# A change to a kernel

A Trainium2 kernel in Tile for eight cores. Each change is traced through the code before it is run; then its result is given, and at the end why.

## The inputs

From the reference program:

~~~python
kernel_name = 'mk_flamingo_gated_d1_seqx_r4_dae9aa'
~~~

The reference program's inputs, by name, type and shape, before any split over the cores:

~~~text
x: bfloat16 [64, 128, 256]
ctx_1024: bfloat16 [64, 128, 256]
mask_BxSxS2_ff1: bfloat16 [64, 128, 128]
g_xattn: bfloat16 [1]
g_ffn: bfloat16 [1]
L0_xattn_Wq: bfloat16 [256, 256]
L0_xattn_bq: bfloat16 [256]
L0_xattn_Wk: bfloat16 [256, 256]
L0_xattn_bk: bfloat16 [256]
L0_xattn_Wv: bfloat16 [256, 256]
L0_xattn_bv: bfloat16 [256]
L0_xattn_Wo: bfloat16 [256, 256]
L0_xattn_bo: bfloat16 [256]
L0_ffn_gate_w: bfloat16 [8, 256]
L0_ffn_w_gate: bfloat16 [8, 1024, 256]
L0_ffn_w_up: bfloat16 [8, 1024, 256]
L0_ffn_w_down: bfloat16 [8, 256, 1024]
~~~

## The kernel

This version passes the check below. Parts that the changes do not touch are left out, as marked.

~~~python
import bisect
import heapq
import numpy as np
from concourse import bass_isa, mybir
from concourse.replica_groups import get_cc_xor_peer_info
F32 = mybir.dt.float32
BF = mybir.dt.bfloat16
I32 = mybir.dt.int32
AF = mybir.ActivationFunctionType
OP = mybir.AluOpType
AX = mybir.AxisListType
ALL8 = ("core_a", "core_b", "hbm")
NB = 8
GB = 4
# ... lines 15 to 20 stand in the diff
        "ctx_1024": (ALL8, None, None),
        "mask_BxSxS2_ff1": (ALL8, None, None),
        "L0_ffn_w_gate": (ALL8, None, None),
        "L0_ffn_w_up": (ALL8, None, None),
        "L0_ffn_w_down": (ALL8, None, None),
    }
# ... lines 27 to 34 left out
class Plan:
# ... lines 36 to 39 left out
    def add(self, name, where, deps, fn, acq=(), rel=(), at=0.0, each=None):
        self.tasks[name] = dict(name=name, where=where, deps=list(deps), fn=fn, acq=acq, rel=rel, at=at, all=dict(each or {}), n=len(self.tasks))
    def ranks(self):
        T = self.tasks
# ... lines 44 to 61 left out
    def run(self, rank, only, hold):
        T, wire = self.tasks, self.WIRE
        free, slots = {}, dict(self.slots)
# ... lines 65 to 73 left out
        while events:
# ... lines 75 to 84 left out
            while i < len(avail):
# ... lines 86 to 114 left out
                for o in self.outs[n]:
                    miss[o] -= 1
                    if not miss[o]:
                        at = T[o]["at"]
                        for q in T[o]["deps"]:
                            fin, by = done[q]
                            at = max(at, fin + (0.0 if by == "P" and "P" in T[o]["where"] else wire))
# ... lines 122 to 131 left out
def kernel(tc, ins, outs):
    nc = tc.nc
    PE, DVE, ACT, POOL, SP = nc.tensor, nc.vector, nc.scalar, nc.gpsimd, nc.sync
# ... lines 135 to 142 left out
    ):
        def t(shape, dt, name):
            return big.tile(shape, dt, name=name)
# ... lines 146 to 149 left out
        def te(shape, dt, name):
            return early.tile(shape, dt, name=name)
        wnat = te([128, 3, 8, 256], BF, "wnat")
        xs = te([128, NB, 256], BF, "xs")
        xnT, cT, qEO, kT = {}, {}, {}, {}
        wT = te([128, 4, 2, 256], BF, "wT")
        cs = te([128, NB, 256], BF, "cs")
# ... lines 157 to 165 stand in the diff
        def wload(eng, i):
            nm = ("Wq", "Wk", "Wv", "Wo")[i]
            eng.dma_start(out=wproj[:, i], in_=ins["L0_xattn_" + nm][:, :].rearrange("(n p) d -> p n d", p=128))
        def bload(eng, dst, src, g):
            eng.dma_start(out=dst[:, g * GB:(g + 1) * GB], in_=src[g * GB:(g + 1) * GB].rearrange("b p d -> p b d"))
        def eload(eng, w):
            if w < 2:
                eng.dma_start(out=wnat[:, w], in_=ins[("L0_ffn_w_gate", "L0_ffn_w_up")[w]][0].rearrange("(n p) d -> p n d", p=128))
            else:
                eng.dma_start(out=wnat[:, 2].rearrange("p (a n) d -> p a (n d)", a=2),
                              in_=ins["L0_ffn_w_down"][0].rearrange("(a p) i -> p a i", p=128))
        for h in range(2):
            SP.dma_start(out=xs[:, 2 * h:2 * h + 2], in_=x_in[2 * h:2 * h + 2].rearrange("b p d -> p b d"))
        ACT.dma_start(out=cst[:], in_=table[:, :])
        wload(SP, 1)
# ... lines 181 to 187 stand in the diff
            bload(SP, mb, mask_in, 0)
            SP.dma_start(out=gg[:, 0:1], in_=ins["g_xattn"][:].partition_broadcast(128))
            SP.dma_start(out=gg[:, 1:2], in_=ins["g_ffn"][:].partition_broadcast(128))
            SP.dma_start(out=bvT[:], in_=ins["L0_xattn_bv"][:].rearrange("(c p) -> p c", p=128))
        eload(SP, 1)
        wload(SP, 3)
        SP.dma_start(out=bo_b[:], in_=ins["L0_xattn_bo"][:].partition_broadcast(128))
        bload(SP, xs, x_in, 1)
        bload(SP, cs, ctx_in, 1)
        bload(SP, mb, mask_in, 1)
        eload(SP, 2)
        SP.dma_start(out=gw, in_=ins["L0_ffn_gate_w"][:, :])
        order = tc.manual_schedule(engines={mybir.EngineType.DVE, mybir.EngineType.Activation, mybir.EngineType.PE, mybir.EngineType.Pool})
        order.__enter__()
        ident = t([128, 128], BF, "ident")
        identf = cst[:, 0:128]
        sE, sO = cst[:, 128:129], cst[:, 129:130]
        iota = cst[:, 130:162]
        ph = t([128, 8], F32, "ph")
        DVE.memset(ph[:], -0.5)
        neg = t([128, 1], F32, "neg")
        DVE.memset(neg[:], -1e9)
        euler = t([128, GB, 8], F32, "euler")
        DVE.memset(euler[:], float(np.exp(1.0)))
        va = te([128, NB, 16, 17], BF, "va")
        POOL.memset(va[:, :, :, 16:17], 1.0)
        warm = t([128, 1], F32, "warm")
# ... lines 215 to 222 stand in the diff
        wall = [t([128, 8, 2048], BF, f"wall{i}") for i in range(3)]
        xinT = [t([128, 2, E, GB * K], BF, f"xinT{g}") for g in range(NG)]
        GT = [t([128, E, 128], BF, f"GT{g}") for g in range(NG)]
        em = GT[1]
        gwT = t([128, 2, 8], BF, "gwT")
        rden = t([128, NB, 16], F32, "rden")
        xn2 = [wk.tile([128, GB, 256], BF, name=f"xn2_{g}", bufs=1) for g in range(NG)]
        xe = wk.tile([128, E, 256], BF, name="xe", bufs=1)
        L = {}
        wown = {}
        plan = Plan({"tr": 2, "mm": 2, "S": 2, "M": 4, "pt": 2, "at": 2, "aT": 1, "sg": 2})
        def task(name, where, deps, fn, acq=(), rel=(), at=0.0, each=None):
            plan.add(name, where, deps, fn, acq, rel, at, each)
        def trps():
            return psB.tile([128, 1024], BF, name="tr", tag="tr", bufs=2)
        def mmps():
            return psB.tile([128, 512], F32, name="mm", tag="mm", bufs=2)
        def trps_f():
            return psB.tile([128, 512], F32, name="tr", tag="tr", bufs=2)
        def copy(e, dst, src):
            if e == "D":
                DVE.tensor_copy(dst, src)
            else:
# ... lines 246 to 256 stand in the diff
                L["wp", w] = p = trps()
                for dk in range(2):
                    for ot in range(2):
                        PE.transpose(p[:, (dk * 2 + ot) * 128:(dk * 2 + ot + 1) * 128], wproj[:, w, ot, dk * 128:(dk + 1) * 128], ident[:])
            task(f"wt{w}", {"P": 0.43}, ["ident", f"W{w}"], f, acq=("tr",))
            def f(e, w=w):
                src = pair(L.pop(("wp", w))[:, 0:512])
                if w < 3:
                    copy(e, wT[:, w], src)
                else:
                    DVE.tensor_scalar(wT[:, 3], src, tg[:, 0:1], None, OP.mult)
            task(f"w{w}", {"D": 0.34, "A": 0.49} if w < 3 else {"D": 0.4}, [f"wt{w}"] + (["tanh"] if w == 3 else []), f, rel=("tr",))
        for g in range(NG):
            for h in range(2):
                b0 = g * GB + 2 * h
                def f(e, g=g, h=h, b0=b0):
                    L["mv", g, h] = mv = wk.tile([128, 2, 2], F32, name="mv1")
                    sts = [wk.tile([128, 6], F32, name=f"st1{i}") for i in range(2)]
                    for i in range(2):
                        DVE.bn_stats(sts[i][:], xs[:, b0 + i])
                    for i in range(2):
# ... lines 278 to 284 stand in the diff
                task(f"lp{g},{h}", {"G": 0.67}, [f"ln{g},{h}"], f)
                def f(e, g=g, h=h, b0=b0):
                    L["xn", g, h] = xn = early.tile([128, 2, 256], BF, name="xn1", tag="xn1", bufs=2)
                    mv, rs = L.pop(("mv", g, h)), L.pop(("rs", g, h))
                    for i in range(2):
                        DVE.tensor_scalar(xn[:, i], xs[:, b0 + i], mv[:, i, 0:1], rs[:, i:i + 1], OP.subtract, OP.mult)
                task(f"la{g},{h}", {"D": 0.52}, [f"lp{g},{h}"] + ([f"xt{g - 1},{h}"] if g else []) + ([f"la{g},0"] if h else []), f)
                def f(e, g=g, h=h):
                    src = L.pop(("xn", g, h))
                    L["tx", g, h] = p = trps()
                    for dk in range(2):
                        for i in range(2):
                            PE.transpose(p[:, dk * 256 + i * 128: dk * 256 + (i + 1) * 128], src[:, i, dk * 128:(dk + 1) * 128], ident[:])
                task(f"xt{g},{h}", {"P": 0.28 if g else 0.43}, [f"la{g},{h}", "ident"], f, acq=("tr",))
                def f(e, g=g, h=h):
                    if g not in xnT:
                        xnT[g] = early.tile([128, 2, 512], BF, name="xT", tag="xT", bufs=1)
                    copy(e, xnT[g][:, :, h * 256:(h + 1) * 256], pair(L.pop(("tx", g, h))[:, 0:512]))
                task(f"xT{g},{h}", {"D": 0.34, "A": 0.49}, [f"xt{g},{h}"] + (["q0,0p", "q0,1p"] if g else []), f, rel=("tr",))
                def f(e, g=g, h=h):
# ... lines 305 to 327 stand in the diff
                for dk in range(2):
                    for bl in range(GB):
                        PE.transpose(p[:, dk * 512 + bl * 128: dk * 512 + (bl + 1) * 128], src[:, bl, dk * 128:(dk + 1) * 128], ident[:])
            task(f"ct{g}", {"P": 0.55 if g else 0.86}, [f"c{g}", "ident"], f, acq=("tr",))
            def f(e, g=g):
                cT[g] = early.tile([128, 2, 512], BF, name="cT", tag="cT", bufs=1)
                copy(e, cT[g][:], pair(L.pop(("tc", g))[:]))
            task(f"cT{g}", {"D": 0.6, "A": 0.9}, [f"ct{g}"] + (["k0,0p", "k0,1p", "v0,0p", "v0,1p"] if g else []), f, rel=("tr",))
            for c in range(2):
                def f(e, g=g, c=c):
                    L["k", g, c] = p = mmps()
                    for dk in range(2):
                        PE.matmul(p[:], lhsT=wT[:, 1, dk, c * 128:(c + 1) * 128], rhs=cT[g][:, dk], start=dk == 0, stop=dk == 1)
                task(f"k{g},{c}p", {"P": 0.5 if g else 0.85}, [f"cT{g}", "w1"], f, acq=("mm",))
                def f(e, g=g, c=c):
                    if g not in kT:
                        kT[g] = early.tile([128, 2, 512], BF, name=f"kT{g}", tag=("kT", "wproj")[g], bufs=1)
                    p = L.pop(("k", g, c))
                    if e == "A":
                        ACT.activation(kT[g][:, c], p[:], AF.Identity, bias=bk_f[:, c:c + 1])
                    else:
                        DVE.tensor_scalar(kT[g][:, c], p[:], bk_f[:, c:c + 1], None, OP.add)
                task(f"k{g},{c}", {"A": 0.57, "D": 0.62}, [f"k{g},{c}p", "bias"] + (["wt3"] if g else []), f, rel=("mm",))
            for h in range(2):
                def f(e, g=g, h=h):
                    L["v", g, h] = p = mmps()
                    for bb in range(2):
# ... lines 355 to 379 stand in the diff
                PE.matmul(pb[:, 0:256], lhsT=bvT[:, dk:dk + 1].to_broadcast([128, 128]), rhs=wT[:, 3, dk], start=dk == 0, stop=dk == 1)
        task("browp", {"P": 0.3}, ["bv", "w3"], f, acq=("mm",))
        task("brow", {"D": 0.4}, ["browp", "bo", "tanh"],
             lambda e: DVE.scalar_tensor_tensor(brow[:], bo_b[:], tg[:, 0:1], L.pop("brow")[:, 0:256], OP.mult, OP.add), rel=("mm",))
        for b in range(NB):
            task(f"xb{b}", {"G": 0.63}, ["brow", "x1" if b >= GB else "x0b"], lambda e, b=b: POOL.tensor_tensor(xb[:, b], xs[:, b], brow[:], OP.add))
        def f(e):
            L["gw"] = p = trps()
            for dk in range(2):
                PE.transpose(p[:, dk * 8:(dk + 1) * 8], gw[:, dk * 128:(dk + 1) * 128], ident[0:8, 0:8])
        task("gwt", {"P": 0.1}, ["gw", "ident"], f, acq=("tr",))
        task("gwT", {"D": 0.1, "A": 0.1}, ["gwt"], lambda e: copy(e, gwT[:], pair(L.pop("gw")[:, 0:16])), rel=("tr",))
        col = tc.collective(replica_groups=groups, shared_outs=[w[:] for w in wall], sems=3)
        cc = col.__enter__()
        for w in range(3):
            for h in range(2):
                def f(e, w=w, h=h):
                    L["e", w, h] = p = trps()
                    for i in range(8):
                        if w < 2:
                            src = wnat[:, w, i, h * 128:(h + 1) * 128]
                        else:
# ... lines 402 to 408 stand in the diff
                    copy(e, wown[w][:, h * 1024:(h + 1) * 1024], L.pop(("e", w, h))[:])
# ... lines 410 to 416 stand in the diff
            g, bl = b // GB, b % GB
# ... lines 418 to 431 stand in the diff
                            L["pt", b] = early.tile([128, 4, 512], BF, name="pt", tag="pt", bufs=2)
                        else:
                            if b == 6:
                                L["ptx"] = early.tile([128, 3, 4, 512], BF, name="ptx", tag="wnat", bufs=1)
                            L["pt", b] = L["ptx"][:, b - 6]
# ... lines 437 to 443 stand in the diff
                    (DVE if e == "D" else POOL).tensor_tensor(p, p, em[:, b].unsqueeze(1).to_broadcast([128, 8, 128]), OP.mult)
                task(f"z{b},{h}", {"D": 0.6, "G": 2.4}, [f"p{b},{h}", f"mask{g}"], f)
            def f(e, b=b):
                pt = L.pop(("pt", b))
                L["o", b] = o = psB.tile([128, 16, 32], F32, name="mm", tag="mm", bufs=2)
                for j in range(4):
                    for c in range(2):
# ... lines 451 to 457 stand in the diff
                L["at", b] = at = wk.tile([128, 16, 16], BF, name="at")
                DVE.tensor_tensor(at[:], o[:, :, 0:16], rden[:, b].unsqueeze(2).to_broadcast([128, 16, 16]), OP.mult)
            task(f"a{b}", {"D": 0.34}, [f"ar{b}"], f, acq=("at",), rel=("mm",))
            def f(e, b=b):
                at = L.pop(("at", b))
# ... lines 463 to 469 stand in the diff
            task(f"aT{b}", {"D": 0.2, "A": 0.3}, [f"ta{b}"], f, acq=("aT",), rel=("tr",))
            def f(e, b=b):
                aT = L.pop(("aT", b))
                L["y", b] = p = mmps()
                for dk in range(2):
                    PE.matmul(p[:, 0:256], lhsT=aT[:, dk], rhs=wT[:, 3, dk], start=dk == 0, stop=dk == 1)
            task(f"y{b}", {"P": 0.27}, [f"aT{b}", "w3"], f, acq=("mm",), rel=("aT",))
            task(f"r{b}", {"D": 0.34}, [f"y{b}", f"xb{b}"],
                 lambda e, b=b: DVE.tensor_tensor(x1[:, b], L.pop(("y", b))[:, 0:256], xb[:, b], OP.add), rel=("mm",))
            def f(e, b=b):
                L["st2", b] = st = wk.tile([128, 6], F32, name="st2", bufs=2)
                DVE.bn_stats(st[:], x1[:, b])
            task(f"ls{b}", {"D": 0.34}, [f"r{b}"] + ([f"lv{b - 2}"] if b > 1 else []), f)
            def f(e, b=b):
                L["mv2", b] = mv = wk.tile([128, 2], F32, name="mv2", bufs=4)
                DVE.bn_aggr(mv[:], L.pop(("st2", b))[:])
            task(f"lv{b}", {"D": 0.08}, [f"ls{b}"] + ([f"lb{b - 4}"] if b > 3 else []), f)
            def f(e, b=b):
                L["ve2", b] = ve = wk.tile([128, 1], F32, name="ve2", bufs=4)
                DVE.tensor_scalar(ve[:], L["mv2", b][:, 1:2], 1e-5, None, OP.add)
            task(f"le{b}", {"D": 0.07}, [f"lv{b}"], f)
            def f(e, b=b):
                L["rs2", b] = rs = wk.tile([128, 1], F32, name="rs2", bufs=4)
                POOL.tensor_tensor(rs[:], L.pop(("ve2", b))[:], ph[:, 0:1], OP.pow)
            task(f"lq{b}", {"G": 0.51}, [f"le{b}"], f)
            task(f"lb{b}", {"D": 0.34, "G": 1.2}, [f"lq{b}"],
                 lambda e, b=b, g=g, bl=bl: (DVE if e == "D" else POOL).tensor_scalar(xn2[g][:, bl], x1[:, b], L.pop(("mv2", b))[:, 0:1], L.pop(("rs2", b))[:], OP.subtract, OP.mult))
            def f(e, b=b, g=g, bl=bl):
# ... lines 498 to 504 stand in the diff
                copy(e, L["x2T", g][:, :, bl], pair(L.pop(("tn", b))[:, 0:256]))
            task(f"xT2{b}", {"D": 0.2, "A": 0.3}, [f"tn{b}"] + (["lg0"] if g else []), f, rel=("tr",))
        onesf = t([128, 1], F32, "onesf")
        DVE.memset(onesf[:], 1.0)
        flag = t([1, 2], I32, "flag")
        def redo(g):
            sc = wk.tile([128, 512], F32, name="g_sc", tag="P", bufs=1)
            mx = wk.tile([128, 512], F32, name="g_mx", tag="Gt", bufs=1)
            pe = wk.tile([128, 512], BF, name="g_pe", tag="sg", bufs=2)
            at = wk.tile([128, 16, 16], BF, name="g_at", tag="w0", bufs=1)
            aT = wk.tile([128, 2, 128], BF, name="g_aT", tag="pm", bufs=1)
            rd = wk.tile([128, 4], F32, name="g_r", bufs=1)
            st = wk.tile([128, 6], F32, name="g_st", bufs=1)
# ... lines 518 to 525 stand in the diff
                    r = slice(32 * j, 32 * j + 32)
                    S = bank(F32)
                    PE.matmul(S[:], lhsT=mb[:, b], rhs=ident[:].unsqueeze(1).to_broadcast([128, 4, 128]), start=True, stop=False)
                    for c in range(2):
                        PE.matmul(S[:, c * 256:(c + 1) * 256], lhsT=kT[g][r, c, bl * 128:(bl + 1) * 128], rhs=qEO[g][r, c, bl], start=False, stop=c == 1)
                    DVE.tensor_copy(sc[:], S[:])
                    POOL.partition_all_reduce(mx[:], sc[:], 128, bass_isa.ReduceOp.max)
                    DVE.tensor_tensor(sc[:], sc[:], mx[:], OP.subtract)
                    ACT.activation(pe[:], sc[:], AF.Exp)
                    o = bank(F32)
                    for i, (c, par) in enumerate(((0, 0), (0, 1), (1, 0), (1, 1))):
                        PE.matmul(o[:, i * 32:i * 32 + 17], lhsT=pe[:, i * 128:(i + 1) * 128], rhs=va[:, b, 8 * c + 2 * j + par], start=True, stop=True)
                    ov = o[:, 0:128].rearrange("p (i d) -> p i d", i=4)
                    DVE.reciprocal(rd[:], ov[:, :, 16])
                    DVE.tensor_tensor(at[:].rearrange("p (c j q) d -> p j c q d", c=2, j=4)[:, j], ov[:, :, 0:16].rearrange("p (c q) d -> p c q d", c=2),
                                      rd[:].rearrange("p (c q) -> p c q", c=2).unsqueeze(3).to_broadcast([128, 2, 2, 16]), OP.mult)
# ... lines 542 to 561 left out
        for g in range(NG):
            def f(e, g=g):
                r = rden[:, g * GB:(g + 1) * GB].rearrange("p b h -> p (b h)")
                lo = wk.tile([128, GB * 16], F32, name="lo", tag="sel", bufs=1)
                DVE.tensor_scalar(lo[:], r, 1e-20, None, OP.is_ge)
                L["cnt", g] = cnt = wk.tile([128, 1], F32, name="cnt")
                DVE.scalar_tensor_tensor(lo[:], r, 1e20, lo[:], OP.is_le, OP.mult, accum_out=cnt[:])
            task(f"fa{g}", {"D": 0.4}, [f"a{g * GB + i}" for i in range(GB)], f)
            def f(e, g=g):
                L["fl", g] = p = mmps()
                PE.matmul(p[0:1, 0:1], lhsT=L.pop(("cnt", g))[:], rhs=onesf[:], start=True, stop=True)
            task(f"fb{g}", {"P": 0.15}, [f"fa{g}"], f, acq=("mm",))
            task(f"fc{g}", {"D": 0.1}, [f"fb{g}"], lambda e, g=g: DVE.tensor_copy(flag[:, g:g + 1], L.pop(("fl", g))[0:1, 0:1]), rel=("mm",))
            def f(e, g=g):
                good = nc.values_load(flag[0:1, g:g + 1], engines=(mybir.EngineType.PE, mybir.EngineType.DVE, mybir.EngineType.Activation, mybir.EngineType.Pool),
                                      min_val=0, max_val=128 * 64)
                with tc.If(good != 128 * 64, preferred_fallthrough_block=False):
                    redo(g)
            task(f"if{g}", {"none": 0.0}, [f"fc{g}"] + [f"xT2{g * GB + i}" for i in range(GB)] + (["gT0p"] + [f"ga0,{i}" for i in range(GB)] if g else []), f,
                 acq=("tr", "tr", "sg"), rel=("tr", "tr", "sg"), each={"P": 1.2, "D": 0.5, "A": 0.5, "G": 0.5, "wait": 1.2})
        for g in range(NG):
            def f(e, g=g):
                L["lg", g] = pl = mmps()
# ... lines 585 to 591 stand in the diff
                DVE.tensor_reduce(mx[:], lg, AX.X, OP.max)
                L["df", g] = df = wk.tile([128, GB, 8], F32, name="df", bufs=1)
                DVE.tensor_tensor(df[:], lg, mx[:].unsqueeze(2).to_broadcast([128, GB, 8]), OP.subtract)
            task(f"ra{g}", {"D": 0.35}, [f"lg{g}"], f, rel=("mm",))
            def f(e, g=g):
                L["ex", g] = ex = wk.tile([128, GB, 8], F32, name="ex", bufs=1)
                df = L.pop(("df", g))
                if g == 0:
                    ACT.activation(ex[:], df[:], AF.Exp)
                else:
                    POOL.tensor_tensor(ex[:], euler[:], df[:], OP.pow)
            task(f"rb{g}", {"A": 0.12} if g == 0 else {"G": 5.4}, [f"ra{g}"], f)
            def f(e, g=g):
                ex = L.pop(("ex", g))
                sm = wk.tile([128, GB], F32, name="sm")
                DVE.tensor_reduce(sm[:], ex[:], AX.X, OP.add)
# ... lines 608 to 612 left out
            def f(e, g=g):
                L["afg", g] = afg = wk.tile([128, GB * 8], BF, name="afg")
                POOL.tensor_scalar(afg[:], L["af", g][:].rearrange("p b e -> p (b e)"), tg[:, 1:2], None, OP.mult)
            task(f"rg{g}", {"G": 0.34}, [f"rc{g}", "tanh"], f)
            def f(e, g=g):
                L["pa", g] = pa = mmps()
                PE.transpose(pa[0:32, 0:128], L["af", g][:].rearrange("p b e -> p (b e)"), identf)
            task(f"rd{g}", {"P": 0.2}, [f"rc{g}"], f, acq=("mm",))
            def f(e, g=g):
                L["w0", g] = w0 = wk.tile([32, 128], F32, name="w0", bufs=1)
                DVE.tensor_copy(w0[:], L.pop(("pa", g))[0:32, 0:128])
            task(f"re{g}", {"D": 0.2}, [f"rd{g}"], f, rel=("mm",))
            for r in range(4):
                def f(e, g=g, r=r):
                    L["m8", g] = m8 = wk.tile([32, 8], F32, name="m8")
                    DVE.max(m8[:], L["w0", g][:])
# ... lines 629 to 631 left out
            def f(e, g=g):
                L["sel", g] = sel = wk.tile([32, 128], F32, name="sel", bufs=1)
                DVE.tensor_scalar(sel[:], L.pop(("w0", g))[:], 0.0, None, OP.is_lt)
            task(f"rl{g}", {"D": 0.14}, [f"rk{g},3"], f)
            def f(e, g=g):
                L["cum", g] = cum = wk.tile([32, 128], F32, name="cum", bufs=1)
                DVE.tensor_tensor_scan(cum[:], cst[0:32, 130:131].to_broadcast([32, 128]), L["sel", g][:], 0.0, OP.mult, OP.add)
            task(f"ru{g}", {"D": 0.34}, [f"rl{g}"], f)
            def f(e, g=g):
                L["pm", g] = pm = wk.tile([32, 128], F32, name="pm", bufs=1)
                DVE.tensor_tensor(pm[:], L.pop(("cum", g))[:], L.pop(("sel", g))[:], OP.mult)
            task(f"rp{g}", {"D": 0.2}, [f"ru{g}"], f)
            def f(e, g=g):
                L["pp", g] = pp = mmps()
                PE.transpose(pp[:, 0:32], L.pop(("pm", g))[:], identf[0:32, 0:32])
            task(f"rm{g}", {"P": 0.15}, [f"rp{g}"], f, acq=("mm",))
            def f(e, g=g):
                L["pos", g] = pos = wk.tile([128, GB, E], F32, name="pos", bufs=1)
                DVE.tensor_copy(pos[:], L.pop(("pp", g))[:, 0:32].rearrange("p (b e) -> p b e", b=GB))
            task(f"rn{g}", {"D": 0.1}, [f"rm{g}"], f, rel=("mm",))
            for bl in range(GB):
                def f(e, g=g, bl=bl):
                    if bl == 0:
                        L["P", g] = wk.tile([128, GB, E, K], BF, name="P", bufs=1)
                    DVE.tensor_tensor(L["P", g][:, bl], iota.unsqueeze(1).to_broadcast([128, E, K]), L["pos", g][:, bl].unsqueeze(2).to_broadcast([128, E, K]), OP.is_equal)
                old = [f"gt0,{i}" for i in range(GB)] + [f"ga0,{i}" for i in range(GB)] if g and bl == 0 else []
                task(f"P{g},{bl}", {"D": 0.34}, [f"P{g},{bl - 1}" if bl else f"rn{g}"] + old, f)
                def f(e, g=g, bl=bl):
                    if bl == 0:
                        L["Gt", g] = wk.tile([128, GB, E, K] if g else [128, E, GB, K], BF, name="Gt", bufs=1)
                    POOL.tensor_tensor(L["Gt", g][:, bl] if g else L["Gt", g][:, :, bl], L["P", g][:, bl], L["afg", g][:, bl * 8:(bl + 1) * 8].unsqueeze(2).to_broadcast([128, E, K]), OP.mult)
                task(f"gt{g},{bl}", {"G": 0.58}, [f"P{g},{bl}", f"rg{g}"] + ([f"gt{g},{bl - 1}"] if bl else []) + (["gT0p"] if g else []), f)
                def f(e, g=g, bl=bl):
                    L["px", g, bl] = px = mmps()
                    for dk in range(2):
                        PE.matmul(px[:, dk * 256:(dk + 1) * 256], lhsT=xn2[g][:, bl, dk * 128:(dk + 1) * 128], rhs=L["P", g][:, bl].rearrange("p e k -> p (e k)"), start=True, stop=True)
# ... lines 668 to 670 left out
            def f(e, g=g):
                L["gT", g] = p = trps()
                flat = L["Gt", g][:].rearrange("p a b k -> p (a b k)")
                for i in range(8):
                    PE.transpose(p[:, i * 128:(i + 1) * 128], flat[:, i * 128:(i + 1) * 128], ident[:])
            task(f"gT{g}p", {"P": 0.55}, [f"gt{g},{i}" for i in range(GB)], f, acq=("tr",))
            task(f"gT{g}", {"D": 0.6, "A": 0.9}, [f"gT{g}p"], lambda e, g=g: copy(e, GT[g][:], L.pop(("gT", g))[:].rearrange("p (e t) -> p e t", e=E)), rel=("tr",))
        def f(e):
            for w in range(3):
                cc.wait_inc(cc.sems[w], L["inc", w], acquire=[wall[w][:]])
            col.__exit__(None, None, None)
# ... lines 682 to 688 left out
        for k in range(2 * E):
            g, ex = divmod(k, E)
            for ig in range(2):
                for w in range(2):
# ... lines 693 to 709 left out
                    if w:
                        deps = [f"gg{k},{ig}"] + ([f"mu{k - 1},{ig}"] if k else [])
                    else:
                        deps = [f"gv{k},0"] if ig else [f"gv{k - 1},1"] if k else ["gathered", "wall0", "wall1", f"p{NB - 1},1"]
# ... lines 714 to 722 left out
                def f(e, k=k, ig=ig):
                    L["sg", k, ig] = sg = wk.tile([128, 512], BF, name="sg", bufs=2)
                    ACT.activation(sg[:], L.pop(("gu", k, ig, 0))[:], AF.Silu)
                task(f"si{k},{ig}", {"A": 0.48}, [f"gg{k},{ig}"] + ([f"p{NB - 1},1", "rb0"] if k == 0 and ig == 0 else []) + ([f"si{k - 1 + ig},{1 - ig}"] if k or ig else []), f, acq=("sg",), rel=("M",))
                def f(e, k=k, ig=ig):
                    DVE.tensor_tensor(L["hT", k][:, ig * 4:(ig + 1) * 4].rearrange("p n t -> p (n t)"), L.pop(("sg", k, ig))[:], L.pop(("gu", k, ig, 1))[:], OP.mult)
                task(f"mu{k},{ig}", {"D": 0.61}, [f"si{k},{ig}", f"gv{k},{ig}"], f, rel=("M", "sg"))
            if g == 0:
                def f(e, k=k, ex=ex):
                    hT = L.pop(("hT", k))
                    L["pd", k] = pd = mmps()
                    for ik in range(8):
                        PE.matmul(pd[:, 0:256], lhsT=hT[:, ik], rhs=wall[2][:, ex, ik * 256:(ik + 1) * 256], start=ik == 0, stop=ik == 7)
# ... lines 736 to 738 left out
        for q in range(2):
            for bl in range(GB):
                def f(e, q=q, bl=bl):
                    L["pq", q, bl] = pd = mmps()
                    for ik in range(8):
                        for i in range(4):
                            ex = 4 * q + i
                            PE.matmul(pd[32 * i:32 * i + 32, 0:256], lhsT=L["hT", E + ex][:, ik, bl * K:(bl + 1) * K],
                                      rhs=wall[2][:, ex, ik * 256:(ik + 1) * 256], start=ik == 0, stop=ik == 7, tile_position=(0, 32 * i))
                prev = [f"dq{q},{bl - 1}"] if bl else [f"dq0,{GB - 1}"] if q else ["sc0"]
                task(f"dq{q},{bl}", {"P": 1.06}, [f"mu{E + 4 * q + i},{ig}" for i in range(4) for ig in range(2)] + prev, f, acq=("mm",))
                task(f"xq{q},{bl}", {"A": 0.26, "D": 0.34}, [f"dq{q},{bl}"],
                     lambda e, q=q, bl=bl: copy(e, L["xl"][:, bl * 2 + q], L.pop(("pq", q, bl))[:, 0:256]), rel=("mm",))
        def f(e):
            early_cm.__exit__(None, None, None)
            L["late"] = tc.sbuf_pool(name="late", bufs=1, reuse_waits="tile")
            L["pool"] = L["late"].__enter__()
            L["gath"] = L["pool"].tile([128, 8, NB, 256], BF, name="gath")
            L["hl"] = L["pool"].tile([128, E, 8, 128], BF, name="hl")
# ... lines 758 to 760 left out
            L["gc"] = L["gcol"].__enter__()
        task("late", {"none": 0.0}, [f"r{b}" for b in range(NB)] + ["gathered", "gwT", "if1"] + [f"xe{k}" for k in range(4)], f)
        def f(e):
            L["so"] = so = [psB.tile([128, 512], F32, name=n, tag=n, bufs=2) for n in ("mm", "tr", "mm", "tr")]
            for ex in range(E):
# ... lines 766 to 772 stand in the diff
            task(f"ob0,{bl}", {"D": 0.34}, ["sc0", f"r{bl}"] + ([f"ob0,{bl - 1}"] if bl else []), f, rel=(("mm", "tr")[bl % 2],))
            def f(e, bl=bl):
                L["sl", bl] = so = trps_f()
                for q in range(2):
                    PE.matmul(so[:, 0:256], lhsT=GT[1][:, bl * 2 + q], rhs=L["xl"][:, bl * 2 + q], start=q == 0, stop=q == 1)
            task(f"sc1,{bl}", {"P": 0.27}, ["gT1", f"xq0,{bl}", f"xq1,{bl}"], f, acq=("tr",))
            task(f"ob1,{bl}", {"D": 0.34}, [f"sc1,{bl}"],
                 lambda e, bl=bl: DVE.tensor_tensor(L["ob"][1][:, bl], L.pop(("sl", bl))[:, 0:256], x1[:, GB + bl], OP.add), rel=("tr",))
        for g in range(NG):
            def f(e, g=g):
                gc, gath, ob = L["gc"], L["gath"], L["ob"][g]
                parts = [(i, i + 1, 1 + i) for i in range(GB)] if g else [(0, GB, 0)]
                for arm in tc.SwitchCoreId([mybir.EngineType.Pool, mybir.EngineType.SP]):
                    r = arm.logical % 8
                    for lo, hi, sem in parts:
                        b0, b1 = g * GB + lo, g * GB + hi
                        if r:
                            peer = get_cc_xor_peer_info(arm.logical % 128, r, node_id_4=arm.node_id_4)
                            gc.remote_dma(gath[:, r, b0:b1], ob[:, lo:hi], remote_sem=gc.sems[sem], pid=peer.peer_pid,
# ... lines 792 to 816 left out
~~~

## The check

Each version is built for the chip and then run in the instruction-level simulator with its race detector on. The run must end, and the outputs must be finite and agree with the reference within bounds. A version can fail by a data race, a semaphore race, a deadlock, NaN or inf, wrong values, a read of memory that it has not written, or a refusal by the build. The simulator fills memory that was never written with NaN and refuses most reads of bytes that still belong to an earlier tile. Tile gives a tile its slot at its first write; tiles of one tag take their slots in the order in which the code first writes them, while other ready work may be reordered; a deadlock over slots is found when the kernel is built.

## Change 1, to the kernel above

~~~diff
--- before.py
+++ after.py
@@ -15,6 +15,7 @@
 NG = 2
 E = 8
 K = 32
+PEM = 2
 def input_shard_spec():
     return {
         "x": (ALL8, None, None),
@@ -157,9 +158,9 @@
         mb = te([128, NB, 128], BF, "mb")
         cst = t([128, 256], F32, "cst")
         wproj = te([128, 4, 2, 256], BF, "wproj")
-        gwb = te([33, 256], BF, "gwb")
-        gw, bqr = gwb[0:8], gwb[32:33]
+        gw = te([8, 256], BF, "gw")[:]
         bk = t([128, 2], BF, "bk")
+        bq = t([128, 2], BF, "bq")
         bvT = t([128, 2], BF, "bvT")
         bo_b = te([128, 256], BF, "bo_b")
         gg = t([128, 2], BF, "gg")
@@ -181,7 +182,7 @@
         bload(ACT, cs, ctx_in, 0)
         with nc.allow_non_contiguous_dma(reason="small bias columns"):
             SP.dma_start(out=bk[:], in_=ins["L0_xattn_bk"][:].rearrange("(c p) -> p c", p=128))
-            SP.dma_start(out=bqr, in_=ins["L0_xattn_bq"][:].unsqueeze(0))
+            SP.dma_start(out=bq[:], in_=ins["L0_xattn_bq"][:].rearrange("(c p) -> p c", p=128))
             wload(SP, 0)
             eload(SP, 0)
             wload(SP, 2)
@@ -215,8 +216,7 @@
         ACT.activation(warm[:], ph[:, 0:1], AF.Exp)
         tg = t([128, 2], F32, "tg")
         bk_f = t([128, 2], F32, "bk_f")
-        one = t([128, 1], BF, "one")
-        DVE.memset(one[:], 1.0)
+        bqs = [t([128, 2], F32, f"bq{par}") for par in range(2)]
         xb = t([128, NB, 256], F32, "xb")
         x1 = xb
         brow = te([128, 256], F32, "brow")
@@ -246,11 +246,15 @@
                 ACT.copy(dst, src)
         def pair(ap):
             return ap.rearrange("p (a b) -> p a b", a=2)
-        for name, at in dict(x0=2.5, x0b=2.9, cst=2.75, W1=3.2, c0=4.0, bk=4.7, bq=4.8, W0=5.0, e0=6.5, W2=6.9, mb0=7.3, gg=8.1, bv=8.5, e1=10.5,
+        for name, at in dict(x0=2.5, x0b=2.9, cst=2.75, W1=3.2, c0=4.0, bk=4.7, bq=4.9, W0=5.0, e0=6.5, W2=6.9, mb0=7.3, gg=8.1, bv=8.5, e1=10.5,
                              W3=10.9, bo=11.1, x1=11.9, c1=12.7, mb1=13.2, e2=15.0, gw=15.2).items():
             task(name, {"load": 0.0}, [], None, at=at)
         task("ident", {"D": 0.14}, ["cst"], lambda e: DVE.tensor_copy(ident[:], cst[:, 0:128]))
         task("bias", {"D": 0.07}, ["bk"], lambda e: DVE.tensor_copy(bk_f[:], bk[:]))
+        def f(e):
+            for par, sc in enumerate((sE, sO)):
+                DVE.tensor_scalar(bqs[par][:], bq[:], sc, None, OP.mult)
+        task("biasq", {"D": 0.15}, ["bq", "cst"], f)
         task("tanh", {"A": 0.1}, ["gg"], lambda e: ACT.activation(tg[:], gg[:], AF.Tanh))
         for w in (1, 0, 2, 3):
             def f(e, w=w):
@@ -278,7 +282,7 @@
                         DVE.bn_aggr(mv[:, i], sts[i][:])
                     L["ve", g, h] = ve = wk.tile([128, 2], F32, name="ve1")
                     DVE.tensor_scalar(ve[:], mv[:, :, 1], 1e-5, None, OP.add)
-                task(f"ln{g},{h}", {"D": 1.0}, ["x1" if g else ("x0", "x0b")[h]] + ([f"la{g - 1},{h}"] if g else []), f)
+                task(f"ln{g},{h}", {"D": 1.07}, ["x1" if g else ("x0", "x0b")[h]] + ([f"la{g - 1},{h}"] if g else []), f)
                 def f(e, g=g, h=h):
                     L["rs", g, h] = rs = wk.tile([128, 2], F32, name="rs1")
                     POOL.tensor_tensor(rs[:], L.pop(("ve", g, h))[:], ph[:, 0:2], OP.pow)
@@ -305,23 +309,24 @@
                     L["q", g, h] = p = mmps()
                     for c in range(2):
                         pc = p[:, c * 256:(c + 1) * 256]
-                        PE.matmul(pc, lhsT=bqr[:, c * 128:(c + 1) * 128], rhs=one[32:33, 0:1].to_broadcast([1, 256]), start=True, stop=False)
                         for dk in range(2):
-                            PE.matmul(pc, lhsT=wT[:, 0, dk, c * 128:(c + 1) * 128], rhs=xnT[g][:, dk, h * 256:(h + 1) * 256], start=False, stop=dk == 1)
-                task(f"q{g},{h}p", {"P": 0.8 if g else 1.1}, [f"xT{g},{h}", "w0", "bq"], f, acq=("mm",))
+                            PE.matmul(pc, lhsT=wT[:, 0, dk, c * 128:(c + 1) * 128], rhs=xnT[g][:, dk, h * 256:(h + 1) * 256], start=dk == 0, stop=dk == 1)
+                task(f"q{g},{h}p", {"P": 0.58 if g else 0.7}, [f"xT{g},{h}", "w0"], f, acq=("mm",))
                 for par in range(2):
                     def f(e, g=g, h=h, par=par):
                         if g not in qEO:
                             qEO[g] = early.tile([128, 2, GB, 2, 128], BF, name=f"qEO{g}", tag=("qEO", "cs")[g], bufs=1)
                         pv = L["q", g, h][:].rearrange("p (c b q) -> p c b q", c=2, b=2)
                         dst = qEO[g][:, :, 2 * h:2 * h + 2, par]
-                        sc = (sE, sO)[par]
+                        sc, bi = (sE, sO)[par], bqs[par]
                         if e == "A":
-                            ACT.activation(dst, pv, AF.Identity, scale=sc)
+                            for c in range(2):
+                                ACT.activation(dst[:, c], pv[:, c], AF.Identity, scale=sc, bias=bi[:, c:c + 1])
                         else:
-                            DVE.tensor_scalar(dst, pv, sc, None, OP.mult)
-                    deps = [f"q{g},{h}p", "cst"] + (["ct1"] if g else []) + ([f"q{g},{h},0"] if par else [])
-                    task(f"q{g},{h},{par}", {"A": 0.52, "D": 0.67}, deps, f, rel=("mm",) if par else ())
+                            DVE.scalar_tensor_tensor(dst, pv, sc,
+                                                     bi[:].unsqueeze(2).unsqueeze(3).to_broadcast([128, 2, 2, 128]), OP.mult, OP.add)
+                    deps = [f"q{g},{h}p", "biasq"] + (["ct1"] if g else []) + ([f"q{g},{h},0"] if par else [])
+                    task(f"q{g},{h},{par}", {"A": 0.66, "D": 0.67}, deps, f, rel=("mm",) if par else ())
             def f(e, g=g):
                 src = cs[:, g * GB:(g + 1) * GB]
                 L["tc", g] = p = trps()
@@ -355,25 +360,25 @@
                         bl = h * 2 + bb
                         for dk in range(2):
                             PE.matmul(p[:, bb * 256:(bb + 1) * 256], lhsT=cT[g][:, dk, bl * 128:(bl + 1) * 128], rhs=wT[:, 2, dk], start=dk == 0, stop=dk == 1)
-                task(f"v{g},{h}p", {"P": 0.52}, [f"cT{g}", "w2"], f, acq=("mm",))
+                task(f"v{g},{h}p", {"P": 0.58}, [f"cT{g}", "w2"], f, acq=("mm",))
                 def f(e, g=g, h=h):
                     b = g * GB + h * 2
                     copy(e, va[:, b:b + 2, :, 0:16], L.pop(("v", g, h))[:].rearrange("p (b h d) -> p b h d", b=2, h=16))
                 task(f"v{g},{h}", {"D": 0.6, "A": 0.66}, [f"v{g},{h}p"], f, rel=("mm",))
-            def additive(g):
-                POOL.tensor_scalar(mb[:, g * GB:(g + 1) * GB], mb[:, g * GB:(g + 1) * GB], 1e9, -1e9, OP.mult, OP.add)
-            def f(e, g=g):
+            lo, hi = max(PEM, g * GB), (g + 1) * GB
+            def additive(lo, hi):
+                POOL.tensor_scalar(mb[:, lo:hi], mb[:, lo:hi], 1e9, -1e9, OP.mult, OP.add)
+            if g == 0:
+                task("mask", {"G": 0.3}, ["mb0"], lambda e: additive(0, PEM))
+            def f(e, g=g, lo=lo, hi=hi):
                 L["mt", g] = p = trps()
-                for bl in range(GB):
-                    PE.transpose(p[:, bl * 128:(bl + 1) * 128], mb[:, g * GB + bl], ident[:])
-            g and task(f"mt{g}", {"P": 0.3}, [f"mb{g}", "ident"], f, acq=("tr",))
-            def f(e, g=g):
-                src = L.pop(("mt", g))[:, 0:512].rearrange("p (b q) -> p b q", b=GB)
-                ACT.activation(em[:, g * GB:(g + 1) * GB], src, AF.Exp, bias=neg[:, 0:1], scale=1e9)
-            if g:
-                task(f"mask{g}", {"A": 0.49}, [f"mt{g}"], f, rel=("tr",))
-            else:
-                task("mask0", {"G": 0.6}, ["mb0"], lambda e: additive(0))
+                for b in range(lo, hi):
+                    PE.transpose(p[:, (b - lo) * 128:(b - lo + 1) * 128], mb[:, b], ident[:])
+            task(f"mt{g}", {"P": 0.07 * (hi - lo) + 0.08}, [f"mb{g}", "ident"], f, acq=("tr",))
+            def f(e, g=g, lo=lo, hi=hi):
+                src = L.pop(("mt", g))[:, 0:128 * (hi - lo)].rearrange("p (b q) -> p b q", b=hi - lo)
+                ACT.activation(em[:, lo:hi], src, AF.Exp, bias=neg[:, 0:1], scale=1e9)
+            task(f"mask{g}", {"A": 0.57 if g else 0.38}, [f"mt{g}"], f, rel=("tr",))
         def f(e):
             L["brow"] = pb = mmps()
             for dk in range(2):
@@ -402,7 +407,7 @@
                             ik = h * 4 + i // 2
                             src = wnat[:, 2].rearrange("p (a n) d -> p a (n d)", a=2)[:, i % 2, ik * 128:(ik + 1) * 128]
                         PE.transpose(p[:, i * 128:(i + 1) * 128], src, ident[:])
-                task(f"et{w},{h}", {"P": 0.55}, [f"e{w}", "ident"], f, acq=("tr",))
+                task(f"et{w},{h}", {"P": 0.6}, [f"e{w}", "ident"], f, acq=("tr",))
                 def f(e, w=w, h=h):
                     if w not in wown:
                         wown[w] = early.tile([128, 2048], BF, name="wown", tag="wown", bufs=2)
@@ -410,7 +415,7 @@
                 task(f"ew{w},{h}", {"D": 0.6, "A": 0.9}, [f"et{w},{h}"] + (["ag0", "ew1,0", "ew1,1"] if w == 2 else []), f, rel=("tr",))
             def f(e, w=w):
                 L["inc", w] = cc.remote_dma_broadcast_einops(wall[w][:], wown[w][:], remote_sem=cc.sems[w], repeat="R p c -> S p R c")
-            task(f"share{w}", {"G": 0.1}, [f"ew{w},0", f"ew{w},1"] + ([f"share{w - 1}"] if w else []), f)
+            task(f"share{w}", {"G": 0.7}, [f"ew{w},0", f"ew{w},1"] + ([f"share{w - 1}"] if w else []), f)
             task(f"ag{w}", {"bulk": 11.65}, [f"share{w}", "e2"], None)
             task(f"wall{w}", {"load%d" % w: 2.0}, [f"ag{w}"], None)
         for b in range(NB):
@@ -418,14 +423,14 @@
             for h in range(2):
                 def f(e, b=b, g=g, bl=bl, h=h):
                     L["S", b, h] = S = psA.tile([128, 2, 512], F32, name="S", tag="S")
-                    for jj in range(0 if g else 2):
+                    for jj in range(2 if b < PEM else 0):
                         PE.matmul(S[:, jj], lhsT=mb[:, b], rhs=ident[:].unsqueeze(1).to_broadcast([128, 4, 128]), start=True, stop=False)
                     for c in range(2):
                         for jj in range(2):
                             r = slice(64 * h + 32 * jj, 64 * h + 32 * jj + 32)
-                            PE.matmul(S[:, jj, c * 256:(c + 1) * 256], lhsT=kT[g][r, c, bl * 128:(bl + 1) * 128], rhs=qEO[g][r, c, bl], start=bool(g), stop=bool(g) or c == 1)
+                            PE.matmul(S[:, jj, c * 256:(c + 1) * 256], lhsT=kT[g][r, c, bl * 128:(bl + 1) * 128], rhs=qEO[g][r, c, bl], start=b >= PEM, stop=b >= PEM or c == 1)
                 prev = ([f"s{b},0"] if h else ([f"s{b - 1},1"] if b else [])) + ([f"p{b - 1},{h}"] if b else [])
-                task(f"s{b},{h}", {"P": 0.3 if g else 0.83}, ["ident"] + ([] if g else ["mask0"]) + ([] if h else [f"k{g},0", f"k{g},1", f"q{g},{bl // 2},1"]) + prev, f, acq=("S",))
+                task(f"s{b},{h}", {"P": 0.83 if b < PEM else 0.34}, ["ident"] + (["mask"] if b < PEM else []) + ([] if h else [f"k{g},0", f"k{g},1", f"q{g},{bl // 2},1"]) + prev, f, acq=("S",))
                 def f(e, b=b, h=h):
                     if h == 0:
                         if b < 6:
@@ -437,7 +442,7 @@
                     ACT.activation(L["pt", b][:, 2 * h:2 * h + 2], L.pop(("S", b, h))[:], AF.Exp)
                 task(f"p{b},{h}", {"A": 0.86}, [f"s{b},{h}"] + ([f"p{b},0"] if h else []) + (["et2,0", "et2,1"] if b > 5 else []) + ([f"o{b - 2}"] if h == 0 and 2 <= b < 6 else []), f,
                      acq=("pt",) if h == 0 and b < 6 else (), rel=("S",))
-                if not g:
+                if b < PEM:
                     continue
                 def f(e, b=b, h=h):
                     p = L["pt", b][:, 2 * h:2 * h + 2].rearrange("p j (i q) -> p (j i) q", q=128)
@@ -451,7 +456,7 @@
                         for par in range(2):
                             h = 8 * c + 2 * j + par
                             PE.matmul(o[:, h, 0:17], lhsT=pt[:, j, c * 256 + par * 128: c * 256 + (par + 1) * 128], rhs=va[:, b, h], start=True, stop=True)
-            task(f"o{b}", {"P": 0.45}, [f"{"z" if g else "p"}{b},{h}" for h in range(2)] + [f"v{g},{bl // 2}"], f, acq=("mm",), rel=("pt",) if b < 6 else ())
+            task(f"o{b}", {"P": 0.49}, [f"{"z" if b >= PEM else "p"}{b},{h}" for h in range(2)] + [f"v{g},{bl // 2}"], f, acq=("mm",), rel=("pt",) if b < 6 else ())
             task(f"ar{b}", {"D": 0.17}, [f"o{b}"], lambda e, b=b: DVE.reciprocal(rden[:, b], L["o", b][:, :, 16]))
             def f(e, b=b):
                 o = L.pop(("o", b))
@@ -463,7 +468,7 @@
                 L["ta", b] = p = trps()
                 for dk in range(2):
                     PE.transpose(p[:, dk * 128:(dk + 1) * 128], at[:].rearrange("p h d -> p (h d)")[:, dk * 128:(dk + 1) * 128], ident[:])
-            task(f"ta{b}", {"P": 0.14}, [f"a{b}"], f, acq=("tr",), rel=("at",))
+            task(f"ta{b}", {"P": 0.2}, [f"a{b}"], f, acq=("tr",), rel=("at",))
             def f(e, b=b):
                 L["aT", b] = aT = wk.tile([128, 2, 128], BF, name="aT", bufs=1)
                 copy(e, aT[:], pair(L.pop(("ta", b))[:, 0:256]))
@@ -498,7 +503,7 @@
                 L["tn", b] = p = trps()
                 for dk in range(2):
                     PE.transpose(p[:, dk * 128:(dk + 1) * 128], xn2[g][:, bl, dk * 128:(dk + 1) * 128], ident[:])
-            task(f"tn{b}", {"P": 0.14}, [f"lb{b}"], f, acq=("tr",))
+            task(f"tn{b}", {"P": 0.2}, [f"lb{b}"], f, acq=("tr",))
             def f(e, b=b, g=g, bl=bl):
                 if ("x2T", g) not in L:
                     L["x2T", g] = wk.tile([128, 2, GB, 128], BF, name="x2T", bufs=1)
@@ -518,8 +523,7 @@
             mv = wk.tile([128, 2], F32, name="g_mv", bufs=1)
             def bank(dt):
                 return psB.tile([128, 512 if dt == F32 else 1024], dt, name="tr", tag="tr", bufs=2)
-            if g:
-                additive(g)
+            additive(max(PEM, g * GB), (g + 1) * GB)
             for bl in range(GB):
                 b = g * GB + bl
                 for j in range(4):
@@ -585,7 +589,7 @@
                 for bl in range(GB):
                     for dk in range(2):
                         PE.matmul(pl[:, bl * 8:(bl + 1) * 8], lhsT=L["x2T", g][:, dk, bl], rhs=gwT[:, dk], start=dk == 0, stop=dk == 1)
-            task(f"lg{g}", {"P": 0.25}, [f"if{g}", "gwT"], f, acq=("mm",))
+            task(f"lg{g}", {"P": 0.18}, [f"if{g}", "gwT"], f, acq=("mm",))
             def f(e, g=g):
                 lg = L.pop(("lg", g))[:, 0:GB * 8].rearrange("p (b e) -> p b e", b=GB)
                 mx = wk.tile([128, GB], F32, name="mx")
@@ -766,7 +770,7 @@
                 for bl in range(GB):
                     r = slice(32 * bl, 32 * bl + 32)
                     PE.matmul(so[bl][:, 0:256], lhsT=GT[0][r, ex], rhs=xe[r, ex], start=ex == 0, stop=ex == 7)
-        task("sc0", {"P": 1.3}, ["late", "gT0"] + [f"xe{k}" for k in range(E)], f, acq=("mm", "mm", "tr", "tr"))
+        task("sc0", {"P": 1.16}, ["late", "gT0"] + [f"xe{k}" for k in range(E)], f, acq=("mm", "mm", "tr", "tr"))
         for bl in range(GB):
             def f(e, bl=bl):
                 DVE.tensor_tensor(L["ob"][0][:, bl], L["so"][bl][:, 0:256], x1[:, bl], OP.add)
~~~

### Trace

1. Hunks in order.
 - `PEM = 2` is a new constant.
 - `gwb` [33,256] becomes `gw` [8,256]; new `bq` [128,2] BF.
 - The bq DMA now lands as two columns. `one` goes and `bqs` (two [128,2] F32) arrives.
 - New task `biasq`; the `ln` cost changes.
 - `q{g},{h}p` loses its K=1 bias matmul, and the evictions to `qEO` add a bias.
 - `additive(lo, hi)` takes a range. Task `mask` covers mb 0:2. `mt{g}` and `mask{g}` exist for both groups and write `em[:, lo:hi]`.
 - Score matmuls, `z` and the deps of `o` switch on `b < PEM` instead of on `g`.
 - `redo` always calls `additive`. Other edits alter plan costs.

2. The gw tile. `te([8, 256], BF, "gw")[:]` is an AP, and `SP.dma_start(out=gw, ...)` writes all of it. `gwt` transposes `gw[:, dk*128:...]` (8 partitions) against `ident[0:8, 0:8]`, both starting at partition 0. Row bytes stay at 512. The printed lines keep no use of `gwb`, `bqr` or `one`.

3. Layout of the new bias. `rearrange("(c p) -> p c", p=128)` puts channel c*128+p at [p, c]. The q matmul takes `lhsT=wT[:, 0, dk, c*128:(c+1)*128]`, so PSUM partition p in columns c*256.. is the same channel. The scalar for c is `bi[:, c:c+1]`: indices agree. The DMA stands inside `allow_non_contiguous_dma`.

4. Algebra of the bias. Formerly (Wx+bq)*sc; now Wx*sc + bq*sc, with `bqs[par] = bq * sc` for sE, then sO. `enumerate((sE, sO))` matches `(sE, sO)[par]`. The ACTIVATE computes func(scale*in+bias), as the Trainium skill states under "ScalarE: Activation LUTs", so the ACT branch gives the same number. `biasq` waits for `bq` and `cst`. Both q evictions list `biasq`, so `bqs` is written before its first read.

5. Is the DVE form legal? dst is `qEO[g][:, :, 2h:2h+2, par]`, shape [128,2,2,128] with free steps 1024, 256, 1: three free dimensions that do not merge. pv is contiguous PSUM. `bi` is [128,2] unsqueezed twice and broadcast: steps 1, 0, 0. Three free dimensions fit a three-dimensional pattern; the skill names a layout of three 3-D patterns for a two-source instruction but does not tie it to this one. Exactly one tensor is in PSUM. The SBUF tensor and pointer scalar both begin at partition 0, so quadrants agree. The output is SBUF bf16, so no PSUM write rule applies. Some doubt remains only on the builder's dimension limit.

6. The ACT branch writes `dst[:, c]` from `pv[:, c]`, c=0 then 1, each [128,2,128], with fp32 [128,1] scale and bias. Together they cover the old footprint. par=1 depends on `q{g},{h},0` and alone releases `mm`, so the bank lives through both parities.

7. PSUM flags in q. For c=0: dk=0 start, dk=1 accumulate. For c=1: start clears bits over the whole bank, but the c=0 group is complete and its data remain. The PSUM page of the Trainium skill says only the bits are cleared. No group is open across it. The values are right.

8. Mask for g=0. `lo, hi = max(2,0), 4` gives 2,4. `mask` makes mb[:,0:2] additive. `mt0` transposes b=2 to columns 0:128 and b=3 to 128:256. `mask0` reads 0:256 as [p,2,128] into em[:,2:4]. For g=1, lo,hi = 4,8: columns 0:512 into em[:,4:8]. Does the Pool task alter what `mt0` reads? No: the ranges 0:2 and 2:4 are disjoint, and both follow load `mb0`. exp(1e9*m-1e9) is 1 or 0.
 Orientation: the additive matmul with lhsT=mb and the identity yields [k,q], and the transpose yields [k,q] too.

9. Closures. `f` binds lo and hi by default arguments, and `additive` has parameters. The lambda of `mask` calls it with 0 and PEM, safe under late binding.

10. Scores. b=0,1: two mask matmuls start each jj bank, and the products use start=False. b=2: no mask matmul, start=True, stop=True. jj=0 and jj=1 lie in different 2 KiB banks, and within a bank c=0 and c=1 come from one row tile r. At c=1 the bits are cleared but c=0's columns survive. b=7 follows the same path. No read of unwritten PSUM: both c halves are filled for both jj.

11. The consumers. `z{b},{h}` now exists for b=2..7 and waits for `mask{g}`: mask0 for 2,3 and mask1 for 4..7. `o{b}` waits on z when b>=2, else p. Both names exist. Is an unmultiplied pt possibly read for b=2? `o2` lists `z2,0` and `z2,1`, so no. The next holder of its pt slot, `p4,0`, waits on `o2`, after z2.

12. Who else writes `em`, which is GT[1]? Only `gT1`. It needs gt1 tasks, hence rn1, the routing chain and `if1`, hence xT2 of b 4..7. For b=2,3, `gt1,*` needs `gT0p`, which needs P0, `if0`, xT2 2,3, a, o and z. Every em reader precedes the overwrite.

13. redo. redo(0) calls additive(2,4) and redo(1) additive(4,8). Blocks 0,1 are already additive, so none is converted twice and none missed. `if0` follows xT2 0..3, thus `mt0`, so the raw mask is not changed before its transpose. A fully masked row in b=2 gives sum 0, a reciprocal outside the 1e20 bound, and triggers `redo(0)`, the repair group 1 already used.

14. Slots. `mt0` acquires one of two `tr`, and `mask0` on ACT releases it with no dependency besides `mt0`. Could pt wait on tr and tr on pt? Among the tr holders, wt, xt, ct, et, ta and tn need no pt to release. ta needs aT, whose holder y needs mm, the same chain as before for every b. The plan's placement loop is partly left out; nothing printed makes a cycle.

15. Removed names: the old `mask0` Pool task fed `s{b}`, now fed by `mask` for b < PEM. Space grows by a few tens of bytes of [128,2] tiles plus padding, and the total cannot be formed.

16. Weighing. No fault was reached. The riskiest access is the broadcast bias in `scalar_tensor_tensor`, closed by the shape arithmetic of step 5 and by `biasq` in deps. Next is em[:, 2:4], closed by `mask{g}` in the deps of z. A refusal over pattern dimensions or a slot cycle in the unseen plan remains the small risk. The forecast is a pass.

Verdict before the run: it passes the check (chance of passing: 84 in 100).

### Result

The version was refused by the build.

~~~text
AssertionError: scalar_tensor_tensor: in1 lowers to [[2, 128], [1, 2], [0, 2], [0, 128]], which has 3 free dimensions of more than one element; the compiler back end takes at most two besides the partition dimension (contiguous dimensions merge: slice or rearrange the operand so that they do, or issue one scalar_tensor_tensor per outer index) (the compiler back end: "ScalarTensorTensor instruction requires 2D or 3D inputs")
~~~

## Trying a fix

The build refuses `in1` of a `scalar_tensor_tensor`: besides the partition pair [2, 128] it keeps the free pairs [1, 2], [0, 2] and [0, 128], and at most two are allowed. Step 5 derived these steps but took three to fit. The operand is `bi[:].unsqueeze(2).unsqueeze(3).to_broadcast([128, 2, 2, 128])`: step 1 over c, then step 0 over block and query. Change 1 put this form into the DVE branch of the q eviction, in place of a scale-only `tensor_scalar`. The output `dst` has free steps 1024, 256 and 1, which do not merge either, so changing the bias operand alone is not enough. A repair has to fix c per instruction, as the ACT branch does; the bias is then one value per partition and can be a pointer scalar. The other printed `scalar_tensor_tensor` calls, for `brow` and `lo`, have one free dimension.

~~~diff
--- before.py
+++ after.py
@@ -324,6 +324,6 @@
                                 ACT.activation(dst[:, c], pv[:, c], AF.Identity, scale=sc, bias=bi[:, c:c + 1])
                         else:
-                            DVE.scalar_tensor_tensor(dst, pv, sc,
-                                                     bi[:].unsqueeze(2).unsqueeze(3).to_broadcast([128, 2, 2, 128]), OP.mult, OP.add)
+                            for c in range(2):
+                                DVE.tensor_scalar(dst[:, c], pv[:, c], sc, bi[:, c:c + 1], OP.mult, OP.add)
                     deps = [f"q{g},{h}p", "biasq"] + (["ct1"] if g else []) + ([f"q{g},{h},0"] if par else [])
                     task(f"q{g},{h},{par}", {"A": 0.66, "D": 0.67}, deps, f, rel=("mm",) if par else ())
~~~

Each `tensor_scalar` writes [128, 2, 128] with free steps 256 and 1 and reads a contiguous PSUM half. Its two pointer scalars are fp32 [128, 1] columns, the form `la` already uses, so no broadcast tensor is left to lower. The two calls cover the old footprint and compute q*sc + bq*sc. No tile or slot is added. The remaining risk is a fault in the mask or slot changes that the refusal hid; the trace found none, so a pass is likely. Chance of passing: 87 in 100.

The patched version passed the check.

The run confirms that the patch cures the fault for the check; the patched version was not run on a chip. It keeps the bias in the eviction and adds no order. It gives up the single instruction, while the plan's "D": 0.67 stays. "so changing the bias operand alone is not enough" and "has to fix c per instruction" are unproven: the message names only `in1`, and no run tested `dst`.

## Why change 1 failed

The rule comes from the build's message: `scalar_tensor_tensor` takes an input with at most two free dimensions of more than one element, and contiguous dimensions merge. The two zero steps of the broadcast were counted separately. Before the change the DVE branch used `tensor_scalar` on the full `dst`, which has no tensor `in1`. The version with that line passed, but the lines in which the plan picks the engine are partly left out, so it is not shown that this branch was built there. The message does not show whether `dst` would also be refused.

On a chip. The build refuses this version, so no program exists and nothing reaches a chip.

The trace in hindsight. Step 5 had the decisive facts and closed the wrong way. It gave `bi` its steps rightly, then wrote "Three free dimensions fit a three-dimensional pattern". That took all three dimensions of such an input to be free ones; the message counts the partition dimension among them. The step admitted that the layout was not tied to this instruction, yet let the operand stand. Step 16 called the access closed by the shape arithmetic, though it kept a refusal over pattern dimensions as a small risk.

The printed code gave a warning: the surviving `scalar_tensor_tensor` calls, for `brow` and `lo`, use operands with one free dimension, while the replaced line was `DVE.tensor_scalar(dst, pv, sc, None, OP.mult)`. Operands of four dimensions were therefore new to this instruction in the printed lines.

To carry over. When an edit brings in a `scalar_tensor_tensor`, for instance in place of a `tensor_scalar`, write out [step, count] for every tensor input, count the zero steps of a broadcast separately unless they are lowered as one, and allow at most two free dimensions of more than one element; that another instruction takes a pattern does not show that this one does.
